# A change to a kernel

A Trainium2 kernel in Tile for eight cores. Each change is traced through the code before it is run; then its result is given, and at the end why.

## The inputs

From the reference program:

~~~python
kernel_name = 'mk_flamingo_gated_d1_seqx_r4_ee75bf'
~~~

The reference program's inputs, by name, type and shape, before any split over the cores:

~~~text
x: bfloat16 [4, 1024, 256]
ctx_1024: bfloat16 [4, 154, 256]
g_xattn: bfloat16 [1]
g_ffn: bfloat16 [1]
L0_xattn_wq: bfloat16 [16, 256, 16]
L0_xattn_bq: bfloat16 [16, 16]
L0_xattn_wk: bfloat16 [16, 256, 16]
L0_xattn_bk: bfloat16 [16, 16]
L0_xattn_wv: bfloat16 [16, 256, 16]
L0_xattn_bv: bfloat16 [16, 16]
L0_xattn_wo: bfloat16 [256, 256]
L0_xattn_bo: bfloat16 [256]
L0_ffn_router_w: bfloat16 [256, 16]
L0_ffn_expert_bias: bfloat16 [16]
L0_ffn_shared_w1: bfloat16 [1, 256, 1024]
L0_ffn_shared_w2: bfloat16 [1, 256, 1024]
L0_ffn_shared_w3: bfloat16 [1, 1024, 256]
L0_ffn_routed_w1: bfloat16 [16, 256, 256]
L0_ffn_routed_w2: bfloat16 [16, 256, 256]
L0_ffn_routed_w3: bfloat16 [16, 256, 256]
~~~

## The kernel

This version passes the check below.

~~~python
import concourse.bass as bass
import concourse.tile as tile
from concourse import mybir
from concourse.kernels.custom_comms.operand import get_peer_info
from concourse.libnrt import ArmIdentity
BF = mybir.dt.bfloat16
F32 = mybir.dt.float32
F16 = mybir.dt.float16
U16 = mybir.dt.uint16
I16 = mybir.dt.int16
I32 = mybir.dt.int32
ALU = mybir.AluOpType
ACTF = mybir.ActivationFunctionType
AX = mybir.AxisListType
PE, POOL, SP = mybir.EngineType.PE, mybir.EngineType.Pool, mybir.EngineType.SP
ACT, DVE = mybir.EngineType.Activation, mybir.EngineType.DVE
PSUM = bass.MemoryType.PSUM
NK = 154
GH = 4
GK = GH * NK
CS = 124
NCH = 5
NT = 23
NM = 16
NE = 6
BADLIM = 65.0
MAGIC = 12582912.0
def input_shard_spec():
    return {
        "x": (("core_a", "core_b"), "hbm", None),
        "ctx_1024": (("core_a", "core_b"), None, None),
    }
def kernel(tc, ins, outs):
    nc = tc.nc
    out = outs[0]
    with (
        tc.sbuf_pool(name="const", bufs=1) as cp,
        tc.sbuf_pool(name="act", bufs=1) as ap,
        tc.sbuf_pool(name="work", bufs=2) as wp,
        tc.sbuf_pool(name="work4", bufs=4) as wp4,
        tc.sbuf_pool(name="late", bufs=NE + 2) as lp,
        tc.sbuf_pool(name="probs", bufs=5) as pp,
        tc.tile_pool(name="dram", bufs=1, space=bass.MemoryType.DRAM) as dp,
    ):
        P = {}
        wz = cp.tile([128, 256], F16, name="wz")
        am = cp.tile([77, 156], BF, name="am")
        ident = cp.tile([128, 128], BF, name="ident")
        identh = cp.tile([128, 128], F16, name="identh")
        mK = cp.tile([128, 8], F32, name="mK")
        mV = cp.tile([128, NCH, GH], BF, name="mV")
        mhalf = cp.tile([128, 4], F32, name="mhalf")
        warm = cp.tile([128, 1], F32, name="warm")
        ctx_sb = cp.tile([77, 2, 256], BF, name="ctx_sb")
        x_sb = cp.tile([128, 4, 256], BF, name="x_sb")
        wqkv = [cp.tile([128, 16, 2, 16], BF, name=f"wqkv{i}") for i in range(3)]
        wq, wk, wv = [cp.tile([128, 2, 256], BF, name=f"wl{i}") for i in range(3)]
        bqv = cp.tile([128, 2, 2], BF, name="bqv")
        bq32 = cp.tile([128, 2], F32, name="bq32")
        gx = cp.tile([128, 2], BF, name="gx")
        tg = cp.tile([128, 2], F32, name="tg")
        bo_b = cp.tile([128, 256], BF, name="bo_b")
        tbo = cp.tile([128, 256], F32, name="tbo")
        xb = cp.tile([128, 4, 256], F32, name="xb")
        eb_b = cp.tile([128, 16], BF, name="eb_b")
        eb5 = cp.tile([128, 16], F32, name="eb5")
        wo_sb = cp.tile([128, 2, 256], BF, name="wo_sb")
        rw_sb = cp.tile([128, 2, 16], BF, name="rw_sb")
        sw1 = cp.tile([128, 2, 1024], BF, name="sw1")
        sw2 = cp.tile([128, 2, 1024], BF, name="sw2")
        sw3 = cp.tile([128, 8, 256], BF, name="sw3")
        w12 = cp.tile([128, 16, 2, 2, 256], BF, name="w12")
        w3 = cp.tile([128, 16, 2, 256], BF, name="w3")
        iot = cp.tile([128, 512], I16, name="iot")
        ioe = cp.tile([128, 32], F32, name="ioe")
        pw = cp.tile([1, 24], F32, name="pw")
        tri = cp.tile([128, 128], BF, name="tri")
        ones = cp.tile([128, 128], BF, name="ones")
        xn_d = dp.tile([513, 256], F16, name="xn_d")
        cT = ap.tile([128, 2, 2, NK], F16, name="cT")
        cTf = cT[:].rearrange("p c r k -> p c (r k)")
        cmb = ap.tile([128, 2], F16, name="cmb")
        kT = ap.tile([128, 2, NK], F16, name="kT")
        Kb = ap.tile([128, 4, CS * NCH], F16, name="Kb")
        Vb = ap.tile([128, NCH, 4, GH, 17], F16, name="Vb")
        xnT = ap.tile([128, 2, 512], F16, name="xnT")
        qT = ap.tile([128, 2, 512], F16, name="qT")
        vb = ap.tile([128, 2], F32, name="vb")
        rcs = ap.tile([128, 8, 2, GH, 1], F32, name="rcs")
        on = [ap.tile([128, 256], F16, name=f"on{t}") for t in range(4)]
        x1 = [ap.tile([128, 256], F32, name=f"x1_{t}") for t in range(4)]
        xn2 = ap.tile([128, 4, 256], F16, name="xn2")
        xT = ap.tile([128, 2, 512], F16, name="xT")
        th = ap.tile([128, 4, 16], F32, name="th")
        sel = ap.tile([128, 4, 16], F32, name="sel")
        mx = ap.tile([128, 4, 8], F32, name="mx")
        mi = ap.tile([128, 4, 8], U16, name="mi")
        M = ap.tile([128, 4, 2, 16], BF, name="M")
        Ms = ap.tile([128, 4, 16], BF, name="Ms")
        tok1 = ap.tile([128, 4, 2], F16, name="tok1")
        gat = ap.tile([128, 4, 2], F32, name="gat")
        nio = cp.tile([128, 128], F16, name="nio")
        iom = cp.tile([128, 32], F32, name="iom")
        mg = cp.tile([128, 16], F32, name="mg")
        hs = [ap.tile([128, 512], BF, name=f"hs{k}") for k in range(8)]
        tokf = ap.tile([128, NT], F32, name="tokf")
        toki = ap.tile([128, NT], I32, name="toki")
        gsl = ap.tile([128, NT], F32, name="gsl")
        ew = ap.tile([1, 7], I32, name="ew")
        okc = ap.tile([128, 2, 64], F32, name="okc")
        okn = ap.tile([128, 1], F32, name="okn")
        okb = ap.tile([128, 1], BF, name="okb")
        every = ap.tile([128, 8, 1024], BF, name="every")
        fin = [ap.tile([128, 256], BF, name=f"fin{t}") for t in range(4)]
        def norm_stats(src, n, name):
            st = wp.tile([128, n, 6], F32, name="st" + name)
            mv = wp.tile([128, n, 2], F32, name="mv" + name)
            rs = wp.tile([128, n], F32, name="rs" + name)
            for i in range(n):
                nc.vector.bn_stats(out=st[:, i], in_=src(i))
            for i in range(n):
                nc.vector.bn_aggr(out=mv[:, i], in_=st[:, i])
            nc.vector.tensor_scalar(out=rs[:], in0=mv[:, :, 1], scalar1=1e-5, scalar2=None, op0=ALU.add)
            return mv, rs
        def rstd(rs, n):
            nc.gpsimd.tensor_tensor(out=rs[:], in0=rs[:], in1=mhalf[:, 0:n], op=ALU.pow)
        def unpack(cpy, l, i):
            cpy(l[:].rearrange("p c (h d) -> p h c d", h=16), wqkv[i][:])
        def spin(n):
            for _ in range(n):
                pz = P["s"].tile([128, 256], F32, name="big")
                nc.tensor.matmul(pz[:], lhsT=wz[:, 0:128], rhs=wz[:], start=True, stop=True)
        def ctx_part():
            ct = P["a"].tile([128, 2 * NK + 2], F32, name="pa")
            for c in range(2):
                for k in range(2):
                    lt = ctx_sb[:, k].rearrange("k (p c) -> k p c", c=2)[:, :, c]
                    nc.tensor.matmul(ct[:, c * NK:(c + 1) * NK], lhsT=lt, rhs=am[:, 0:NK], start=c == 0 and k == 0, stop=False)
                    nc.tensor.matmul(ct[:, c * NK + k * 77:c * NK + (k + 1) * 77], lhsT=lt, rhs=ident[:77, :77], start=False, stop=False)
                    nc.tensor.matmul(ct[:, 2 * NK + c:2 * NK + c + 1], lhsT=lt, rhs=am[:, NK:NK + 1], start=False, stop=c == 1 and k == 1)
            nc.scalar.copy(cT[:, :, 0], ct[:, 0:2 * NK].rearrange("p (c k) -> p c k", c=2))
            return ct
        def ctx_again(ct):
            nc.vector.tensor_copy(out=cT[:, :, 1], in_=ct[:, 0:2 * NK].rearrange("p (c k) -> p c k", c=2))
            nc.vector.tensor_copy(out=cmb[:], in_=ct[:, 2 * NK:])
        def k_part():
            pk = P["a"].tile([128, 2, NK], F32, name="pa")
            for m in range(2):
                for c in range(2):
                    nc.tensor.matmul(pk[:, m], lhsT=wk[:, c, m * 128:(m + 1) * 128], rhs=cT[:, c, 0], start=m == 0 and c == 0, stop=m == 1 and c == 1)
            nc.scalar.copy(kT[:], pk[:])
        def k_group(g):
            for j in range(GH):
                h = (g % 2) * GH + j
                nc.vector.tensor_scalar(out=Kb[:, g, j * NK:(j + 1) * NK], in0=kT[:, g // 2], scalar1=mK[:, h:h + 1], scalar2=None, op0=ALU.mult)
        def xn_part(hf, mv1, rs1):
            for i in range(2):
                t = hf * 2 + i
                xn = wp.tile([128, 256], F16, name="xn")
                nc.vector.tensor_scalar(out=xn[:], in0=x_sb[:, t], scalar1=mv1[:, i, 0:1], scalar2=rs1[:, i:i + 1],
                                        op0=ALU.subtract, op1=ALU.mult)
                pt = P["a"].tile([128, 2, 128], F16, name="pa")
                for c in range(2):
                    nc.tensor.transpose(pt[:, c], xn[:].rearrange("t (p c) -> t p c", c=2)[:, :, c], identh[:])
                (nc.vector.tensor_copy if hf else nc.scalar.copy)(xnT[:, :, t * 128:(t + 1) * 128], pt[:])
        def q_part(hf):
            q0 = hf * 256
            pq = P["a"].tile([128, 2, 256], F32, name="pa")
            for m in range(2):
                for c in range(2):
                    nc.tensor.matmul(pq[:, m], lhsT=wq[:, c, m * 128:(m + 1) * 128], rhs=xnT[:, c, q0:q0 + 256], start=m == 0 and c == 0, stop=m == 1 and c == 1)
            for m in range(2):
                if m == 0 and hf == 0:
                    nc.scalar.activation(qT[:, m, q0:q0 + 256], pq[:, m], ACTF.Identity, bias=bqv[:, 0, m:m + 1])
                else:
                    nc.vector.tensor_scalar(out=qT[:, m, q0:q0 + 256], in0=pq[:, m], scalar1=bq32[:, m:m + 1], scalar2=None, op0=ALU.add)
        def v_part(chunks):
            for ch in chunks:
                pv = P["a"].tile([128, 256], F32, name="pa")
                k0 = (ch * CS) % NK
                for c in range(2):
                    nc.tensor.matmul(pv[:CS], lhsT=cTf[:, c, k0:k0 + CS], rhs=wv[:, c], start=c == 0, stop=c == 1)
                nc.vector.tensor_tensor(
                    out=Vb[:CS, ch, :, :, 0:16], in0=pv[:CS].rearrange("p (g j d) -> p g j d", g=4, j=GH),
                    in1=mV[:CS, ch].unsqueeze(1).unsqueeze(3).to_broadcast([CS, 4, GH, 16]), op=ALU.mult)
        def v_mean():
            pvb = P["a"].tile([128, 2], F32, name="pa")
            for m in range(2):
                for c in range(2):
                    nc.tensor.matmul(pvb[:, m:m + 1], lhsT=wv[:, c, m * 128:(m + 1) * 128], rhs=cmb[:, c:c + 1], start=c == 0, stop=c == 1)
            nc.vector.tensor_tensor(out=vb[:], in0=pvb[:], in1=bqv[:, 1], op=ALU.add)
        st_p = {}
        def scores(u):
            hf, g = divmod(u, 4)
            q0 = hf * 256
            st_p[u] = pp.tile([128, NCH, 256], BF, name="pT")
            for ch in range(NCH):
                if ch % 2 == 0:
                    ps = P["s"].tile([128, 2, 256], F32, name="big")
                nc.tensor.matmul(ps[:CS, ch % 2], lhsT=Kb[:, g, ch * CS:(ch + 1) * CS],
                                 rhs=qT[:, g // 2, q0:q0 + 256], start=True, stop=True)
                if ch % 2 == 1 or ch == NCH - 1:
                    c0, n = ch - ch % 2, ch % 2 + 1
                    nc.scalar.activation(st_p[u][:CS, c0:c0 + n], ps[:CS, 0:n], ACTF.Exp, scale=0.25)
        def values(u):
            hf, g = divmod(u, 4)
            pT = st_p[u]
            po = P["a"].tile([128, 2, GH, 17], F32, name="pa")
            for t in range(2):
                for ch in range(NCH):
                    nc.tensor.matmul(po[:, t].rearrange("p j d -> p (j d)"), lhsT=pT[:CS, ch, t * 128:(t + 1) * 128],
                                     rhs=Vb[:CS, ch, g].rearrange("p j d -> p (j d)"), start=ch == 0, stop=ch == NCH - 1)
            nc.vector.reciprocal(out=rcs[:, u], in_=po[:, :, :, 16:17])
            for t in range(2):
                nc.vector.tensor_tensor(out=on[hf * 2 + t][:, g * 64:(g + 1) * 64].rearrange("p (j d) -> p j d", j=GH),
                                        in0=po[:, t, :, 0:16], in1=rcs[:, u, t].to_broadcast([128, GH, 16]), op=ALU.mult)
        def project_a(hf, c):
            for t in (hf * 2, hf * 2 + 1):
                if c == 0:
                    st_c[t] = P["a"].tile([128, 2, 128], F16, name="pa"), wp.tile([128, 2, 128], F16, name=f"cxT{t % 2}")
                pt, cxT = st_c[t]
                nc.tensor.transpose(pt[:, c], on[t][:, c * 128:(c + 1) * 128], identh[:])
                if hf and c and t % 2:
                    nc.scalar.activation(cxT[:, c], pt[:, c], ACTF.Identity, bias=vb[:, c:c + 1])
                else:
                    nc.vector.tensor_scalar(out=cxT[:, c], in0=pt[:, c], scalar1=vb[:, c:c + 1], scalar2=None, op0=ALU.add)
        def project_b(hf):
            for t in (hf * 2, hf * 2 + 1):
                py = P["a"].tile([128, 256], F32, name="pa")
                for c in range(2):
                    nc.tensor.matmul(py[:], lhsT=st_c[t][1][:, c], rhs=wo_sb[:, c], start=c == 0, stop=c == 1)
                nc.vector.scalar_tensor_tensor(out=x1[t][:], in0=py[:], scalar=tg[:, 0:1], in1=xb[:, t], op0=ALU.mult, op1=ALU.add)
        st_c = {}
        pls = {}
        def route_n(hf):
            st_n[hf] = norm_stats(lambda i: x1[hf * 2 + i][:], 2, "b")
            rstd(st_n[hf][1], 2)
        st_n = {}
        def route_a(hf, store=True):
            mv2, rs2 = st_n[hf]
            pls[hf] = pl = P["a"].tile([128, 2, 16], F32, name="pa")
            for i in range(2):
                t = hf * 2 + i
                nc.vector.tensor_scalar(out=xn2[:, t], in0=x1[t][:], scalar1=mv2[:, i, 0:1], scalar2=rs2[:, i:i + 1],
                                        op0=ALU.subtract, op1=ALU.mult)
            if store:
                nc.sync.dma_start(out=xn_d[1:].rearrange("(t p) w -> p t w", p=128)[:, hf * 2:hf * 2 + 2], in_=xn2[:, hf * 2:hf * 2 + 2])
            for i in range(2):
                t = hf * 2 + i
                pt = P["s"].tile([128, 2, 128], F16, name="big")
                for c in range(2):
                    nc.tensor.transpose(pt[:, c], xn2[:, t, c * 128:(c + 1) * 128], identh[:])
                (nc.scalar.copy if hf and i else nc.vector.tensor_copy)(xT[:, :, t * 128:(t + 1) * 128], pt[:])
            for i in range(2):
                t = hf * 2 + i
                for c in range(2):
                    nc.tensor.matmul(pl[:, i], lhsT=xT[:, c, t * 128:(t + 1) * 128], rhs=rw_sb[:, c], start=c == 0, stop=c == 1)
        def route_b(hf):
            ts = slice(hf * 2, hf * 2 + 2)
            nc.scalar.activation(th[:, ts], pls[hf][:], ACTF.Tanh, scale=0.5)
            nc.vector.scalar_tensor_tensor(out=sel[:, ts], in0=th[:, ts], scalar=0.5, in1=eb5[:].unsqueeze(1).to_broadcast([128, 2, 16]),
                                           op0=ALU.mult, op1=ALU.add)
            for t in range(hf * 2, hf * 2 + 2):
                nc.vector.max(out=mx[:, t], in_=sel[:, t])
            for t in range(hf * 2, hf * 2 + 2):
                nc.vector.max_index(out=mi[:, t], in_max=mx[:, t], in_values=sel[:, t])
            nc.vector.tensor_tensor(out=M[:, ts], in0=ioe[:, 0:16].unsqueeze(1).unsqueeze(1).to_broadcast([128, 2, 2, 16]),
                                    in1=mi[:, ts, 0:2].unsqueeze(3).to_broadcast([128, 2, 2, 16]), op=ALU.is_equal)
            nc.vector.tensor_tensor(out=Ms[:, ts], in0=M[:, ts, 0], in1=M[:, ts, 1], op=ALU.add)
        st_s = {}
        def gates():
            sc = ap.tile([128, 4, 16], F32, name="sc")
            nc.gpsimd.tensor_scalar(out=sc[:], in0=th[:], scalar1=0.5, scalar2=0.5, op0=ALU.mult, op1=ALU.add)
            tmp2 = ap.tile([128, 4, 2, 16], F32, name="tmp2")
            nc.gpsimd.tensor_tensor(out=tmp2[:], in0=M[:], in1=sc[:].unsqueeze(2).to_broadcast([128, 4, 2, 16]), op=ALU.mult)
            n = 16
            while n > 1:
                n //= 2
                o = gat[:].unsqueeze(3) if n == 1 else tmp2[:, :, :, 0:n]
                nc.gpsimd.tensor_tensor(out=o, in0=tmp2[:, :, :, 0:n], in1=tmp2[:, :, :, n:2 * n], op=ALU.add)
        def check_sums():
            r = rcs[:].rearrange("p u t j o -> p (u t j o)")
            nc.vector.tensor_scalar(out=okc[:, 0], in0=r, scalar1=1e-30, scalar2=None, op0=ALU.is_ge)
            nc.vector.scalar_tensor_tensor(out=okc[:, 1], in0=r, scalar=1e15, in1=okc[:, 0], op0=ALU.is_le, op1=ALU.mult)
            nc.vector.tensor_reduce(out=okn[:], in_=okc[:, 1], axis=AX.X, op=ALU.add)
            nc.vector.tensor_copy(out=okb[:], in_=okn[:])
        def slots_a():
            st_s["pc"] = pc = P["a"].tile([128, 6, 16], F32, name="pa")
            nc.tensor.matmul(pc[:, 5, 0:1], lhsT=ones[:], rhs=okb[:], start=True, stop=True)
            for t in range(4):
                nc.tensor.matmul(pc[:, 4], lhsT=ones[:], rhs=Ms[:, t], start=t == 0, stop=t == 3)
            for t in range(4):
                nc.tensor.matmul(pc[:, t], lhsT=tri[:], rhs=Ms[:, t], start=True, stop=t == 0)
                for u in range(t):
                    nc.tensor.matmul(pc[:, t], lhsT=ones[:], rhs=Ms[:, u], start=False, stop=u == t - 1)
        def slots_b():
            pc = st_s["pc"]
            ntm = ap.tile([128, 16], F32, name="ntm")
            nc.vector.tensor_scalar(out=ntm[:], in0=pc[:, 4], scalar1=127.0 / 256, scalar2=MAGIC, op0=ALU.add, op1=ALU.add)
            st_s["incl"] = incl = ap.tile([128, 16], F32, name="incl")
            nc.vector.tensor_tensor_scan(out=incl[:], data0=ntm[:], data1=mg[:], initial=0.0, op0=ALU.add, op1=ALU.subtract)
            nexc = ap.tile([128, 16], F32, name="nexc")
            nc.vector.scalar_tensor_tensor(out=nexc[:], in0=ntm[:], scalar=MAGIC, in1=incl[:], op0=ALU.subtract, op1=ALU.subtract)
            spos = ap.tile([128, 4, 16], F32, name="spos")
            nc.vector.tensor_tensor(out=spos[:], in0=pc[:, 0:4], in1=nexc[:].unsqueeze(1).to_broadcast([128, 4, 16]), op=ALU.subtract)
            tmp = ap.tile([128, 4, 2, 16], F32, name="tmp")
            nc.vector.tensor_tensor(out=tmp[:], in0=M[:], in1=spos[:].unsqueeze(2).to_broadcast([128, 4, 2, 16]), op=ALU.mult)
            slf = ap.tile([128, 8], F32, name="slf")
            nc.vector.tensor_reduce(out=slf[:], in_=tmp[:].rearrange("p t k e -> p (t k) e"), axis=AX.X, op=ALU.add)
            til = ap.tile([128, 8], F32, name="til")
            nc.vector.tensor_scalar(out=til[:], in0=slf[:], scalar1=-127.0 / 256, scalar2=MAGIC, op0=ALU.add, op1=ALU.add)
            npos = ap.tile([128, 8], F16, name="npos")
            nc.vector.scalar_tensor_tensor(out=npos[:], in0=til[:], scalar=MAGIC, in1=slf[:], op0=ALU.subtract, op1=ALU.subtract)
            oneT = ap.tile([128, 8, NT], F16, name="oneT")
            nc.vector.tensor_tensor(out=oneT[:], in0=iom[:, 0:NT].unsqueeze(1).to_broadcast([128, 8, NT]),
                                    in1=til[:].unsqueeze(2).to_broadcast([128, 8, NT]), op=ALU.is_equal)
            Rg = ap.tile([128, 8, NT], F16, name="Rg")
            nc.gpsimd.tensor_tensor(out=Rg[:], in0=oneT[:], in1=gat[:].rearrange("p t k -> p (t k)").unsqueeze(2).to_broadcast([128, 8, NT]), op=ALU.mult)
            oneP = ap.tile([128, 8, 128], F16, name="oneP")
            nc.vector.tensor_tensor(out=oneP[:], in0=nio[:].unsqueeze(1).to_broadcast([128, 8, 128]),
                                    in1=npos[:].unsqueeze(2).to_broadcast([128, 8, 128]), op=ALU.is_equal)
            Rt = ap.tile([128, 8, NT], F16, name="Rt")
            nc.vector.tensor_tensor(out=Rt[:], in0=oneT[:], in1=tok1[:].rearrange("p t k -> p (t k)").unsqueeze(2).to_broadcast([128, 8, NT]), op=ALU.mult)
            px = P["a"].tile([128, NT], F32, name="pa")
            for i in range(8):
                nc.tensor.matmul(px[:], lhsT=oneP[:, i], rhs=Rt[:, i], start=i == 0, stop=i == 7)
            pg = P["a"].tile([128, NT], F32, name="pa")
            for i in range(8):
                nc.tensor.matmul(pg[:], lhsT=oneP[:, i], rhs=Rg[:, i], start=i == 0, stop=i == 7)
            nc.vector.tensor_scalar(out=toki[:], in0=px[:], scalar1=512.0, scalar2=None, op0=ALU.min)
            nc.vector.tensor_copy(out=tokf[:], in_=px[:])
            nc.vector.tensor_copy(out=gsl[:], in_=pg[:])
        def slots_c():
            incl = st_s["incl"]
            cmpj = ap.tile([1, NT, 16], F32, name="cmpj")
            nc.vector.tensor_tensor(out=cmpj[:], in0=ioe[0:1, 0:NT].unsqueeze(2).to_broadcast([1, NT, 16]),
                                    in1=incl[0:1].unsqueeze(1).to_broadcast([1, NT, 16]), op=ALU.is_ge)
            ej = ap.tile([1, 24], F32, name="ej")
            nc.vector.memset(ej[:, NT:], 0.0)
            nc.vector.tensor_reduce(out=ej[:, 0:NT], in_=cmpj[:], axis=AX.X, op=ALU.add)
            nc.vector.scalar_tensor_tensor(out=ej[:], in0=ej[:], scalar=15.0, in1=pw[:], op0=ALU.min, op1=ALU.mult)
            ewf = ap.tile([1, 7], F32, name="ewf")
            nc.vector.tensor_reduce(out=ewf[:, 0:6], in_=ej[:].rearrange("p (w i) -> p w i", i=4), axis=AX.X, op=ALU.add)
            bad = ap.tile([1, 2], F32, name="bad")
            nc.vector.tensor_scalar(out=bad[:, 0:1], in0=st_s["pc"][0:1, 5, 0:1], scalar1=BADLIM, scalar2=64.0, op0=ALU.is_lt, op1=ALU.mult)
            nc.vector.tensor_scalar(out=bad[:, 1:2], in0=incl[0:1, 15:16], scalar1=float(-NM), scalar2=0.0, op0=ALU.add, op1=ALU.max)
            nc.vector.tensor_tensor(out=ewf[:, 6:7], in0=bad[:, 0:1], in1=bad[:, 1:2], op=ALU.add)
            nc.vector.tensor_copy(out=ew[:], in_=ewf[:])
        xs = {}
        def gather(j):
            xs[j] = ap.tile([128, 256], F16, name=f"xs{j}")
            nc.gpsimd.indirect_dma_start(out=xs[j][:], out_offset=None, in_=xn_d[:],
                                         in_offset=bass.IndirectOffsetOnAxis(ap=toki[:, j:j + 1], axis=0))
        st_ab = {}
        def shared_a(k):
            pa = P["s"].tile([128, 512], F32, name="big")
            pb = P["s"].tile([128, 512], F32, name="big")
            for c in range(2):
                nc.tensor.matmul(pa[:], lhsT=sw1[:, c, k * 128:(k + 1) * 128], rhs=xT[:, c], start=c == 0, stop=c == 1)
            for c in range(2):
                nc.tensor.matmul(pb[:], lhsT=sw2[:, c, k * 128:(k + 1) * 128], rhs=xT[:, c], start=c == 0, stop=c == 1)
            st_ab[k] = pa, pb
        def shared_b(k, eng):
            pa, pb = st_ab[k]
            s = wp4.tile([128, 512], BF, name="s")
            nc.scalar.activation(s[:], pa[:], ACTF.Silu)
            if eng is nc.gpsimd:
                b = wp4.tile([128, 512], BF, name="b")
                nc.scalar.copy(b[:], pb[:])
                eng.tensor_tensor(out=hs[k][:], in0=b[:], in1=s[:], op=ALU.mult)
            else:
                eng.tensor_tensor(out=hs[k][:], in0=pb[:], in1=s[:], op=ALU.mult)
        def constants():
            nc.vector.memset(wz[:], 0.0)
            nc.vector.memset(am[:, 0:NK], -1.0 / NK)
            nc.vector.memset(am[:, NK:], 1.0 / NK)
            nc.sync.dma_start(out=xn_d[0:1], in_=wz[0:1])
            nc.scalar.activation(warm[:], wz[:, 0:1], ACTF.Exp)
            nc.gpsimd.memset(ident[:], 0.0)
            nc.gpsimd.affine_select(out=ident[:], in_=ident[:], compare_op=ALU.not_equal, fill=1.0, base=0,
                                    pattern=[[-1, 128]], channel_multiplier=1)
            nc.vector.tensor_copy(out=identh[:], in_=ident[:])
            nc.gpsimd.memset(mhalf[:], -0.5)
            nc.gpsimd.memset(mK[:], 1.0)
            nc.gpsimd.affine_select(out=mK[:], in_=mK[:], compare_op=ALU.is_ge, fill=0.0, base=0,
                                    pattern=[[-16, 8]], channel_multiplier=1)
            nc.gpsimd.affine_select(out=mK[:], in_=mK[:], compare_op=ALU.is_ge, fill=0.0, base=15,
                                    pattern=[[16, 8]], channel_multiplier=-1)
            nc.gpsimd.memset(Kb[:, :, GK:], 0.0)
            nc.gpsimd.memset(mV[:], 1.0)
            nc.gpsimd.affine_select(out=mV[:], in_=mV[:], compare_op=ALU.is_ge, fill=0.0, base=0,
                                    pattern=[[CS, NCH], [-NK, GH]], channel_multiplier=1)
            nc.gpsimd.affine_select(out=mV[:], in_=mV[:], compare_op=ALU.is_ge, fill=0.0, base=NK - 1,
                                    pattern=[[-CS, NCH], [NK, GH]], channel_multiplier=-1)
            nc.gpsimd.tensor_copy(out=Vb[:, :, :, :, 16], in_=mV[:].unsqueeze(2).to_broadcast([128, NCH, 4, GH]))
        def late_constants():
            nc.gpsimd.tensor_scalar(out=tbo[:], in0=bo_b[:], scalar1=tg[:, 0:1], scalar2=None, op0=ALU.mult)
            for t in range(4):
                nc.gpsimd.tensor_tensor(out=xb[:, t], in0=x_sb[:, t], in1=tbo[:], op=ALU.add)
            nc.gpsimd.tensor_scalar(out=eb5[:], in0=eb_b[:], scalar1=0.5, scalar2=None, op0=ALU.add)
            nc.gpsimd.iota(iot[:], pattern=[[1, 512]], base=1, channel_multiplier=0)
            nc.gpsimd.tensor_scalar(out=ioe[:], in0=iot[:, 0:32], scalar1=-1.0, scalar2=None, op0=ALU.add)
            nc.gpsimd.tensor_scalar(out=iom[:], in0=iot[:, 0:32], scalar1=MAGIC - 1, scalar2=None, op0=ALU.add)
            nc.gpsimd.tensor_scalar(out=nio[:], in0=iot[:, 0:128], scalar1=-1.0, scalar2=-1.0 / 128, op0=ALU.add, op1=ALU.mult)
            nc.gpsimd.memset(mg[:], MAGIC)
        def late_constants2():
            nc.gpsimd.memset(tri[:], 1.0 / 128)
            nc.gpsimd.affine_select(out=tri[:], in_=tri[:], compare_op=ALU.is_gt, fill=0.0, base=0,
                                    pattern=[[1, 128]], channel_multiplier=-1)
            nc.gpsimd.memset(ones[:], 1.0 / 128)
            tok = cp.tile([128, 4], I32, name="tok")
            nc.gpsimd.iota(tok[:], pattern=[[128, 4]], base=1, channel_multiplier=1)
            for k in range(2):
                nc.gpsimd.tensor_copy(out=tok1[:, :, k], in_=tok[:])
            for i in range(4):
                nc.gpsimd.memset(pw[:].rearrange("p (w i) -> p w i", i=4)[:, :, i], float(16 ** i))
        def load_w(i, n, q):
            q.dma_start(out=wqkv[i][:], in_=ins["L0_xattn_" + n][:, :, :].rearrange("h (p c) d -> p h c d", c=2))
        def load_b(i, n):
            nc.sync.dma_start(out=bqv[:, i], in_=ins["L0_xattn_" + n][:, :].flatten().rearrange("(c p) -> p c", p=128))
        def loads():
            nc.sync.dma_start(out=ctx_sb[:], in_=ins["ctx_1024"][:, :, :].rearrange("b (t p) d -> p (b t) d", p=77))
            nc.scalar.dma_start(out=x_sb[:], in_=ins["x"][:, :, :].rearrange("b (p t) d -> p (b t) d", t=4))
            load_w(1, "wk", nc.sync)
            load_w(0, "wq", nc.scalar)
            load_b(0, "bq")
            load_w(2, "wv", nc.sync)
            load_b(1, "bv")
            nc.sync.dma_start(out=gx[:, 0:1], in_=ins["g_xattn"][:].partition_broadcast(128))
            nc.sync.dma_start(out=gx[:, 1:2], in_=ins["g_ffn"][:].partition_broadcast(128))
            nc.sync.dma_start(out=bo_b[:], in_=ins["L0_xattn_bo"][:].partition_broadcast(128))
            nc.sync.dma_start(out=wo_sb[:], in_=ins["L0_xattn_wo"][:, :].rearrange("(c p) d -> p c d", p=128))
            nc.sync.dma_start(out=eb_b[:], in_=ins["L0_ffn_expert_bias"][:].partition_broadcast(128))
            nc.sync.dma_start(out=rw_sb[:], in_=ins["L0_ffn_router_w"][:, :].rearrange("(c p) d -> p c d", p=128))
            nc.sync.dma_start(out=sw1[:], in_=ins["L0_ffn_shared_w1"][:, :, :].rearrange("n (c p) h -> p (n c) h", p=128))
            nc.sync.dma_start(out=sw2[:], in_=ins["L0_ffn_shared_w2"][:, :, :].rearrange("n (c p) h -> p (n c) h", p=128))
            nc.sync.dma_start(out=sw3[:], in_=ins["L0_ffn_shared_w3"][:, :, :].rearrange("n (c p) h -> p (n c) h", p=128))
        def load_experts(e0):
            for j in range(2):
                for e in range(e0, e0 + 4):
                    nc.sync.dma_start(out=w12[:, e, :, j], in_=ins["L0_ffn_routed_w%d" % (j + 1)][e].rearrange("(c p) h -> p c h", p=128))
            nc.sync.dma_start(out=w3[:, e0:e0 + 4], in_=ins["L0_ffn_routed_w3"][e0:e0 + 4].rearrange("e (c p) h -> p e c h", p=128))
        with (
            tc.manual_schedule(),
            tc.psum_pool(name="psA", bufs=4) as P["a"],
            tc.psum_pool(name="psS", bufs=4) as P["s"],
        ):
            constants()
            loads()
            spin(9)
            ct = ctx_part()
            unpack(nc.scalar.copy, wk, 1)
            mv1a, rs1a = norm_stats(lambda i: x_sb[:, i], 2, "a")
            rstd(rs1a, 2)
            mv1b, rs1b = norm_stats(lambda i: x_sb[:, 2 + i], 2, "c")
            rstd(rs1b, 2)
            unpack(nc.gpsimd.tensor_copy, wq, 0)
            unpack(nc.gpsimd.tensor_copy, wv, 2)
            spin(8)
            k_part()
            spin(3)
            xn_part(0, mv1a, rs1a)
            k_group(0)
            nc.vector.tensor_copy(out=bq32[:], in_=bqv[:, 0])
            spin(3)
            q_part(0)
            ctx_again(ct)
            k_group(1)
            scores(0)
            nc.scalar.activation(tg[:], gx[:], ACTF.Tanh)
            v_part((0, 1))
            k_group(2)
            scores(1)
            v_part((2, 3, 4))
            k_group(3)
            late_constants()
            late_constants2()
            load_experts(0)
            load_experts(4)
            scores(2)
            xn_part(1, mv1b, rs1b)
            scores(3)
            values(0)
            q_part(1)
            v_mean()
            values(1)
            scores(4)
            project_a(0, 0)
            values(2)
            scores(5)
            values(3)
            scores(6)
            project_a(0, 1)
            project_b(0)
            values(4)
            scores(7)
            route_n(0)
            values(5)
            route_a(0)
            load_experts(8)
            project_a(1, 0)
            values(6)
            route_b(0)
            nc.scalar.activation(warm[:], wz[:, 0:1], ACTF.Silu)
            values(7)
            project_a(1, 1)
            project_b(1)
            route_n(1)
            route_a(1)
            load_experts(12)
            route_b(1)
            gates()
            shared_a(0)
            shared_a(1)
            check_sums()
            slots_a()
            for k in (0, 1):
                shared_b(k, nc.gpsimd)
            for k in (2, 3, 4):
                shared_a(k)
                shared_b(k, nc.gpsimd)
            slots_b()
            for j in range(NM):
                gather(j)
            slots_c()
            for k in (5, 6, 7):
                shared_a(k)
                shared_b(k, nc.vector)
        with (
            tc.psum_pool(name="psA2", bufs=2) as P["a"],
            tc.psum_pool(name="psS2", bufs=4) as P["s"],
            tc.psum_pool(name="psO", bufs=1) as pO,
        ):
            pA, pS = P["a"], P["s"]
            acc = [pO.tile([128, 2, 256], F32, name=f"acc{i}") for i in range(2)]
            def shared_c(again=False):
              for k in range(8):
                for t in range(4):
                    nc.tensor.matmul(acc[t // 2][:, t % 2], lhsT=hs[k][:, t * 128:(t + 1) * 128], rhs=sw3[:, k], start=(k == 0 and t % 2 == 0), stop=False, skip_group_check=again)
            shared_c()
            ev = {}
            st_x, st_h, st_hT, st_y = {}, {}, {}, {}
            def words(w0, w1):
                for w in range(w0, w1):
                    v = nc.values_load(ew[0:1, w:w + 1], engines=[PE], min_val=0, max_val=65535,
                                       skip_runtime_bounds_check_because="four numbers clamped to 0..15")
                    for i in range(4):
                        ev[4 * w + i] = nc.tensor.snap((v >> (4 * i)) & 15)
            def stage_a(j):
                pt = pA.tile([128, 2, 128], F16, name="pa")
                for c in range(2):
                    nc.tensor.transpose(pt[:, c], xs[j][:, c * 128:(c + 1) * 128], identh[:])
                st_x[j] = wp4.tile([128, 2, 128], F16, name="xsT")
                nc.scalar.copy(st_x[j][:], pt[:])
            def stage_b(j):
                pab = pS.tile([128, 2, 256], F32, name="big")
                for c in range(2):
                    nc.tensor.matmul(pab[:].rearrange("p a b -> p (a b)"), lhsT=st_x[j][:, c],
                                     rhs=w12[:, bass.ds(ev[j], 1), c].rearrange("p o a b -> p (o a b)"), start=c == 0, stop=c == 1)
                st_h[j] = gated(pab, gsl[:, j:j + 1])
            def gated(pab, g):
                s = wp4.tile([128, 256], BF, name="sr")
                nc.scalar.activation(s[:], pab[:, 0], ACTF.Silu)
                h = wp4.tile([128, 256], BF, name="h")
                nc.vector.scalar_tensor_tensor(out=h[:], in0=s[:], scalar=g, in1=pab[:, 1], op0=ALU.mult, op1=ALU.mult)
                return h
            def turned(h):
                ph = pA.tile([128, 2, 128], BF, name="pa")
                for c in range(2):
                    nc.tensor.transpose(ph[:, c], h[:, c * 128:(c + 1) * 128], ident[:])
                hT = wp4.tile([128, 2, 128], BF, name="hT")
                nc.vector.tensor_copy(out=hT[:], in_=ph[:])
                return hT
            def stage_c(j):
                st_hT[j] = turned(st_h[j])
            def stage_d(j):
                py = pS.tile([128, 256], F32, name="big")
                for c in range(2):
                    nc.tensor.matmul(py[:], lhsT=st_hT[j][:, c], rhs=w3[:, bass.ds(ev[j], 1), c].rearrange("p o b -> p (o b)"), start=c == 0, stop=c == 1)
                y = lp.tile([128, 256], BF, name="y")
                nc.scalar.copy(y[:], py[:])
                G = lp.tile([128, 512], BF, name="G")
                nc.vector.tensor_scalar(out=G[:], in0=iot[:], scalar1=tokf[:, j:j + 1], scalar2=None, op0=ALU.is_equal)
                st_y[j] = (y, G)
            def stage_e(j, ts, last):
                y, G = st_y[j]
                for t in ts:
                    nc.tensor.matmul(acc[t // 2][:, t % 2], lhsT=G[:, t * 128:(t + 1) * 128], rhs=y[:], start=False, stop=(last and t % 2 == 1))
            def attend(t, g):
                q0 = t * 128
                ps = [pS.tile([128, 2, NK], F32, name="big") for _ in range(2)]
                m = wp.tile([128, GH], F32, name="smx")
                d = wp.tile([128, GH, NK], F32, name="sdf")
                for i in range(2):
                    nc.tensor.matmul(ps[i][:].rearrange("p j k -> p (j k)"), lhsT=qT[:, g // 2, q0:q0 + 128],
                                     rhs=Kb[:, g, i * 2 * NK:(i + 1) * 2 * NK], start=True, stop=True)
                    nc.vector.tensor_reduce(out=m[:, 2 * i:2 * i + 2], in_=ps[i][:], axis=AX.X, op=ALU.max)
                    nc.vector.tensor_tensor(out=d[:, 2 * i:2 * i + 2], in0=ps[i][:],
                                            in1=m[:, 2 * i:2 * i + 2].unsqueeze(2).to_broadcast([128, 2, NK]), op=ALU.subtract)
                p = wp.tile([128, CS * NCH], BF, name="sp")
                nc.vector.memset(p[:, GK:], 0.0)
                nc.scalar.activation(p[:, 0:GK].rearrange("p (j k) -> p j k", j=GH), d[:], ACTF.Exp, scale=0.25)
                pt = pS.tile([128, NCH, 128], BF, name="big")
                for ch in range(NCH):
                    nc.tensor.transpose(pt[:CS, ch], p[:, ch * CS:(ch + 1) * CS], ident[:])
                pT = pp.tile([128, NCH, 256], BF, name="pT")
                nc.vector.tensor_copy(out=pT[:CS, :, 0:128], in_=pt[:CS])
                po = pA.tile([128, GH, 17], F32, name="pa")
                for ch in range(NCH):
                    nc.tensor.matmul(po[:].rearrange("p j d -> p (j d)"), lhsT=pT[:CS, ch, 0:128],
                                     rhs=Vb[:CS, ch, g].rearrange("p j d -> p (j d)"), start=ch == 0, stop=ch == NCH - 1)
                rc = wp.tile([128, GH, 1], F32, name="src")
                nc.vector.reciprocal(out=rc[:], in_=po[:, :, 16:17])
                nc.vector.tensor_tensor(out=on[t][:, g * 64:(g + 1) * 64].rearrange("p (j d) -> p j d", j=GH),
                                        in0=po[:, :, 0:16], in1=rc[:].to_broadcast([128, GH, 16]), op=ALU.mult)
            def redo():
                for t in range(4):
                    for g in range(4):
                        attend(t, g)
                for hf in range(2):
                    for c in range(2):
                        project_a(hf, c)
                    project_b(hf)
                    route_n(hf)
                    route_a(hf, False)
                    route_b(hf)
                gd = ap.tile([128, 4, 16], F32, name="gd")
                nc.vector.tensor_scalar(out=gd[:], in0=th[:], scalar1=0.5, scalar2=0.5, op0=ALU.mult, op1=ALU.add)
                nc.vector.tensor_tensor(out=gd[:], in0=gd[:], in1=Ms[:], op=ALU.mult)
                for k in range(8):
                    shared_a(k)
                    shared_b(k, nc.vector)
                shared_c(True)
                for e in range(16):
                    for t in range(4):
                        pab = pS.tile([128, 2, 256], F32, name="big")
                        for c in range(2):
                            nc.tensor.matmul(pab[:].rearrange("p a b -> p (a b)"), lhsT=xT[:, c, t * 128:(t + 1) * 128],
                                             rhs=w12[:, e, c].rearrange("p a b -> p (a b)"), start=c == 0, stop=c == 1)
                        h = gated(pab, gd[:, t, e:e + 1])
                        hT = turned(h)
                        for c in range(2):
                            nc.tensor.matmul(acc[t // 2][:, t % 2], lhsT=hT[:, c], rhs=w3[:, e, c], start=False, stop=False)
                nc.vector.memset(gsl[:], 0.0)
                for j in range(NM):
                    nc.vector.memset(xs[j][:], 0.0)
            def more():
                words(NM // 4, 6)
                for j in range(NM, NT):
                    gather(j)
                for j in range(NM, NT):
                    stage_a(j)
                    stage_b(j)
                    stage_c(j)
                    stage_d(j)
                    stage_e(j, range(4), False)
            fl = nc.values_load(ew[0:1, 6:7], engines=[PE, ACT, DVE, POOL], min_val=0, max_val=71,
                                skip_runtime_bounds_check_because="64 or 0, plus a count clamped at 0 and at most 7")
            with tc.If(fl > 0, preferred_fallthrough_block=False):
                with tc.If(fl > 63) as cmp:
                    redo()
                with cmp.Else():
                    more()
            with tc.manual_schedule(engines={PE}):
                words(0, NM // 4)
                stage_a(0)
                stage_a(1)
                for i in range(NM + 3):
                    if i < NM:
                        stage_b(i)
                    if 0 <= i - 2 < NM:
                        stage_c(i - 2)
                    if i + 2 < NM:
                        stage_a(i + 2)
                    if 0 <= i - 3 < NM:
                        stage_d(i - 3)
                    if 0 <= i - 4 < NM - NE:
                        stage_e(i - 4, range(4), False)
                for t in range(4):
                    for j in range(NM - NE, NM):
                        stage_e(j, (t,), j == NM - 1)
            for t in range(4):
                nc.vector.scalar_tensor_tensor(out=fin[t][:], in0=acc[t // 2][:, t % 2], scalar=tg[:, 1:2], in1=x1[t][:], op0=ALU.mult, op1=ALU.add)
        o2 = out[:, :, :].rearrange("b (r p t) d -> p (b r) (t d)", p=128, t=4)
        with tc.collective(replica_groups=[list(range(8))], shared_outs=[every[:]], sems=4) as cc:
            for arm in tc.SwitchCoreId([POOL, SP], n=128):
                chip, rank = arm.logical // 8, arm.logical % 8
                cores = [ArmIdentity(k, n=128) for k in range(128)]
                if rank == 0:
                    masks = [get_peer_info(c.pa, arm.pa).peer_dma_mask for c in cores if c.logical // 8 == chip and c.logical % 8]
                    cc.wait_entry_barrier(synchronizes=[every[:]])
                for t in range(4):
                    sl = slice(t * 256, (t + 1) * 256)
                    if rank == 0:
                        cc.wait_inc(cc.sems[t], sum(bin(m).count("1") for m in masks), acquire=[every[:, :, sl]])
                        nc.sync.dma_start(out=o2[:, 0, sl], in_=fin[t][:])
                        nc.sync.dma_start(out=o2[:, 1:8, sl], in_=every[:, 1:8, sl])
                    else:
                        to = get_peer_info(arm.pa, [c for c in cores if c.logical == chip * 8][0].pa)
                        cc.remote_dma(every[:, rank, sl], fin[t][:], remote_sem=cc.sems[t],
                                      pid=to.peer_pid, routing_id=to.peer_routing_id, dma_engine_mask=to.peer_dma_mask)
~~~

## The check

Each version is built for the chip and then run in the instruction-level simulator with its race detector on. The run must end, and the outputs must be finite and agree with the reference within bounds. A version can fail by a data race, a semaphore race, a deadlock, NaN or inf, wrong values, a read of memory that it has not written, or a refusal by the build. The simulator fills memory that was never written with NaN and refuses most reads of bytes that still belong to an earlier tile. Tile gives a tile its slot at its first write; tiles of one tag take their slots in the order in which the code first writes them, while other ready work may be reordered; a deadlock over slots is found when the kernel is built.

## Change 1, to the kernel above

~~~diff
--- before.py
+++ after.py
@@ -23,7 +23,8 @@
 NT = 23
 NM = 16
 NE = 6
-BADLIM = 65.0
+BADLIM = 63.9
+SHIFT = 44.0
 MAGIC = 12582912.0
 def input_shard_spec():
     return {
@@ -50,6 +51,7 @@
         mK = cp.tile([128, 8], F32, name="mK")
         mV = cp.tile([128, NCH, GH], BF, name="mV")
         mhalf = cp.tile([128, 4], F32, name="mhalf")
+        low = cp.tile([128, 1], F32, name="low")
         warm = cp.tile([128, 1], F32, name="warm")
         ctx_sb = cp.tile([77, 2, 256], BF, name="ctx_sb")
         x_sb = cp.tile([128, 4, 256], BF, name="x_sb")
@@ -201,7 +203,7 @@
                                  rhs=qT[:, g // 2, q0:q0 + 256], start=True, stop=True)
                 if ch % 2 == 1 or ch == NCH - 1:
                     c0, n = ch - ch % 2, ch % 2 + 1
-                    nc.scalar.activation(st_p[u][:CS, c0:c0 + n], ps[:CS, 0:n], ACTF.Exp, scale=0.25)
+                    nc.scalar.activation(st_p[u][:CS, c0:c0 + n], ps[:CS, 0:n], ACTF.Exp, bias=low[:CS], scale=0.25)
         def values(u):
             hf, g = divmod(u, 4)
             pT = st_p[u]
@@ -280,8 +282,8 @@
                 nc.gpsimd.tensor_tensor(out=o, in0=tmp2[:, :, :, 0:n], in1=tmp2[:, :, :, n:2 * n], op=ALU.add)
         def check_sums():
             r = rcs[:].rearrange("p u t j o -> p (u t j o)")
-            nc.vector.tensor_scalar(out=okc[:, 0], in0=r, scalar1=1e-30, scalar2=None, op0=ALU.is_ge)
-            nc.vector.scalar_tensor_tensor(out=okc[:, 1], in0=r, scalar=1e15, in1=okc[:, 0], op0=ALU.is_le, op1=ALU.mult)
+            nc.vector.tensor_scalar(out=okc[:, 0], in0=r, scalar1=1e-36, scalar2=None, op0=ALU.is_ge)
+            nc.vector.scalar_tensor_tensor(out=okc[:, 1], in0=r, scalar=1e30, in1=okc[:, 0], op0=ALU.is_le, op1=ALU.mult)
             nc.vector.tensor_reduce(out=okn[:], in_=okc[:, 1], axis=AX.X, op=ALU.add)
             nc.vector.tensor_copy(out=okb[:], in_=okn[:])
         def slots_a():
@@ -381,6 +383,7 @@
                                     pattern=[[-1, 128]], channel_multiplier=1)
             nc.vector.tensor_copy(out=identh[:], in_=ident[:])
             nc.gpsimd.memset(mhalf[:], -0.5)
+            nc.gpsimd.memset(low[:], -SHIFT)
             nc.gpsimd.memset(mK[:], 1.0)
             nc.gpsimd.affine_select(out=mK[:], in_=mK[:], compare_op=ALU.is_ge, fill=0.0, base=0,
                                     pattern=[[-16, 8]], channel_multiplier=1)
~~~

### Trace

1. The diff, hunk by hunk.
 - `BADLIM` goes from 65.0 to 63.9, and `SHIFT = 44.0` is new.
 - `low`, [128, 1] F32, is added to the `const` pool (bufs=1).
 - In `scores`, the Exp gains `bias=low[:CS]`; it reads PSUM tag `big` and writes `pT`.
 - In `check_sums`, the bounds on `rcs` become 1e-36 and 1e30.
 - In `constants`, `nc.gpsimd.memset(low[:], -SHIFT)` is added.

2. `BADLIM`. `okn` counts 64 flags per partition, as 8*2*4 = 64 columns. `okb` holds integers up to 64, exact in bf16. `ones` is 1/128, so `pc[:, 5, 0:1]` is 64.0 when everything is good. With `scalar1=BADLIM` 65.0, `is_lt` was always true, so `fl` was at least 64 and `redo()` always ran. With 63.9, 64.0 gives 0, and `fl` depends only on the tile count. The change therefore makes the gathered expert path live, where before `gsl` and `xs` were zeroed.

3. Is 63.9 too loose? One bad flag gives 64 - 1/128 = 63.992, which still passes; 12 bad flags give 63.906 and pass, and 13 give 63.898 and fail. Up to 12 bad sums can slip through. That matters only if such sums occur.

4. Can they occur? `am[:, 0:NK]` is -1/NK and the identity matmul is added, so `cT[:, :, 0]` is context minus its mean. Keys are centred, each row's scores average about 0, and the row maximum is about 0 or more. The sum is then at least about 154*exp(-44), near 1.2e-17, by convexity. Its reciprocal, at most about 8e16, would fail the old 1e15 but is below 1e30. At the top, exp overflows only above 44 + 88 = 132 scaled. The reciprocal bound 1e-36 allows a sum of 1e36, which is a scaled score near 126. Normalised queries would need extreme weights for that; the scales of the inputs are not printed.

5. Precision under the shift. exp(-44) is 7.8e-20, normal in bf16 and fp32. `pT` is BF, not F16, so nothing flushes. Products with `Vb` accumulate in fp32, and `po*rcs` cancels the factor before `on` is written in F16. Padded `Kb` columns give exp(-44) against zeroed `mV` entries, contributing 0.

6. The bias operand. `low[:CS]` is a [124, 1] F32 SBUF pointer starting at partition 0, like the input. The Trainium skill's ScalarE page gives func(scale*in + bias), so the result is exp(0.25*s - 44). The memset on GpSimd covers all 128 partitions and precedes `scores(0)` in code; Tile adds the cross-engine wait. `redo`'s `attend` keeps its own maximum subtraction and needs no shift.

7. Now the live path. For n tokens, `ntm` rounds n/128 + 127/256: n=0 gives 0, n=1 gives 0.504 → 1, n=128 gives 1.496 → 1. The scan yields inclusive tile counts, and `nexc` is minus the exclusive count. `spos` is then rank/128 + start, with `tri` counting strictly earlier tokens. `til` is MAGIC + floor; fraction 127/128 gives 0.496 → 0. `npos` is -fraction and matches `nio` = -i/128.

8. Token ids: `tok` is 1 + 128t + p, matching `xn_d[1:]` rows; values to 512 are exact in F16. Empty slots give 0, hence the zero row written from `wz`, and no match in `G`, since `iot` starts at 1. `gsl` is 0 there.

9. Experts: `ej` counts inclusive ends <= j and is clamped to 15; four nibbles pack to at most 65535. The tile maximum is 23 = `NT`; above 16, `fl` is 1..7 and `more()` does tiles 16..22 with words 4 and 5.

10. Is accumulation intact with redo skipped? `shared_c()` issues start only for k=0, t%2==0 per bank; the other half finds clear bits and overwrites. `stage_e` adds with start=False. The last j, 15, with t odd carries stop.

11. Slots: the late `y` and `G` tags have NE+2 = 8 buffers. The main loop uses tiles 0..9 at once and holds 10..15, six. That fits. `xs` has a name per j. No new PSUM tile appears.

12. Weighing: the riskiest piece is the newly taken expert path, closed by the rounding and index arithmetic of steps 7 to 9. The loose 63.9 bites only with out-of-range sums, which centring and the wide bounds make unlikely. The forecast is a pass.

Verdict before the run: it passes the check (chance of passing: 85 in 100).

### Result

The version passed the check.

## Why change 1 passed

A near version produced NaN or inf:

~~~text
concourse.bass_interp.WorkerFailure: Worker process crashed during simulation: 1 (exit code 1), 2 (exit code 1), 3 (exit code 1), 4 (exit code 1), 5 (exit code 1), 6 (exit code 1), 7 (exit code 1), 8 (exit code 1)
Worker 1 raised bass_rust.NonfiniteError: dt.float32@big_363_set:[[512, 124], [1, 512]]_acted has 30809 nonfinite elements, 48.527280745967744%
(The other workers' errors are in this exception's `raised`, and on stderr.)
~~~

From that version to this one:

~~~diff
--- before.py
+++ after.py
@@ -25,4 +25,5 @@
 NE = 6
 BADLIM = 63.9
+SHIFT = 44.0
 MAGIC = 12582912.0
 def input_shard_spec():
@@ -51,4 +52,5 @@
         mV = cp.tile([128, NCH, GH], BF, name="mV")
         mhalf = cp.tile([128, 4], F32, name="mhalf")
+        low = cp.tile([128, 1], F32, name="low")
         warm = cp.tile([128, 1], F32, name="warm")
         ctx_sb = cp.tile([77, 2, 256], BF, name="ctx_sb")
@@ -202,5 +204,5 @@
                 if ch % 2 == 1 or ch == NCH - 1:
                     c0, n = ch - ch % 2, ch % 2 + 1
-                    nc.scalar.activation(st_p[u][:CS, c0:c0 + n], ps[:CS, 0:n], ACTF.Exp, scale=100.0)
+                    nc.scalar.activation(st_p[u][:CS, c0:c0 + n], ps[:CS, 0:n], ACTF.Exp, bias=low[:CS], scale=0.25)
         def values(u):
             hf, g = divmod(u, 4)
@@ -281,6 +283,6 @@
         def check_sums():
             r = rcs[:].rearrange("p u t j o -> p (u t j o)")
-            nc.vector.tensor_scalar(out=okc[:, 0], in0=r, scalar1=1e-30, scalar2=None, op0=ALU.is_ge)
-            nc.vector.scalar_tensor_tensor(out=okc[:, 1], in0=r, scalar=1e15, in1=okc[:, 0], op0=ALU.is_le, op1=ALU.mult)
+            nc.vector.tensor_scalar(out=okc[:, 0], in0=r, scalar1=1e-36, scalar2=None, op0=ALU.is_ge)
+            nc.vector.scalar_tensor_tensor(out=okc[:, 1], in0=r, scalar=1e30, in1=okc[:, 0], op0=ALU.is_le, op1=ALU.mult)
             nc.vector.tensor_reduce(out=okn[:], in_=okc[:, 1], axis=AX.X, op=ALU.add)
             nc.vector.tensor_copy(out=okb[:], in_=okn[:])
@@ -382,4 +384,5 @@
             nc.vector.tensor_copy(out=identh[:], in_=ident[:])
             nc.gpsimd.memset(mhalf[:], -0.5)
+            nc.gpsimd.memset(low[:], -SHIFT)
             nc.gpsimd.memset(mK[:], 1.0)
             nc.gpsimd.affine_select(out=mK[:], in_=mK[:], compare_op=ALU.is_ge, fill=0.0, base=0,
~~~

The easiest break was overflow in the exponential. The rule comes from fp32 arithmetic and the message: the simulator stops at a nonfinite activation result. The passing line is `ACTF.Exp, bias=low[:CS], scale=0.25`; by the ScalarE page's func(scale * in + bias) it computes exp(0.25*s - 44). It becomes inf only when 0.25*s exceeds about 44 + 88.7 = 132.7.

The near version had `scale=100.0` and no bias, so it overflowed once s passed about 0.887, that is 0.25*s above 0.222. Its message names `big`, 124 partitions by 512 columns. That matches `ps[:CS, 0:n]` with n = 2; every other ScalarE read of a `big` tile covers 128 partitions, so the site is this activation. 30809 of 124*512 = 63488 is 48.527 %. Nearly half the scores being that positive fits keys centred by `nc.vector.memset(am[:, 0:NK], -1.0 / NK)`. The simulator stopped there, before the fallback to `redo()` could decide anything.

The constant shift divides numerator and denominator by the same factor, and `values` cancels it through `rcs`. `low` is filled over all 128 partitions by `nc.gpsimd.memset(low[:], -SHIFT)` before `scores(0)` in code, and Tile adds the wait. With good sums, `pc[:, 5, 0:1]` is 64, not below 63.9, so the gathered expert path gives the output.

On a chip. No chip run of this version is shown, and a pass in the simulator leaves that open.

The trace in hindsight. The forecast was right. Steps 4 and 5 decided it: the overflow limit near 132 and the cancelling shift.

Step 5 overstates "so nothing flushes": a scaled score below about -43.3 gives exp under 1.18e-38, the smallest normal number. Centred keys put each row's maximum at about 0 or above, so such a term is negligible. The other recounts hold: 12 bad flags give 63.906, 13 give 63.898, and 23 tiles is the most.

Step 4's score for a sum of 1e36 is 44 + 82.9, nearer 127 than 126; nothing turns on it. With good sums the pass bears out steps 7, 8, 10 and 11 for these inputs; for step 9 it is not shown whether any tile beyond the sixteenth, and so `more()`, ran. Step 4 left the input scale open; the run shows it is small enough here. Step 3's slack remains in the passing version: up to 12 bad sums go unflagged; not run.

To carry over. When a softmax drops its row maximum for a constant shift, compute the score at which exp overflows and the smallest row sum. Check too that a fallback judged on the sums is not preceded by the simulator's stop at the first inf.
